# A change to a kernel

A Trainium2 kernel in Tile. Each change is traced through the code before it is run; then its result is given, and at the end why.

## The kernel

This version passes the check below.

~~~python
from contextlib import ExitStack
import concourse.bass as bass
import concourse.tile as tile
from concourse import mybir
from concourse.masks import make_identity
from concourse._compat import with_exitstack
F32 = mybir.dt.float32
AF = mybir.ActivationFunctionType
ALU = mybir.AluOpType
AX = mybir.AxisListType
PSUM = bass.MemoryType.PSUM
P = 128
S = 4096
D = 256
DC = D // P
H = 8
DH = D // H
WIN = 64
F1 = 1024
FC1 = F1 // P
E = 8
FE = 816
FCE = -(-FE // P)
NT = S // P
G = 512
NG = S // G
TG = G // P
EPS = 1e-5
MASKED = -1e30
LOWEST = -3e38
@with_exitstack
def block_kernel(ctx: ExitStack, tc: tile.TileContext, a: dict, out: bass.AP):
    nc = tc.nc
    const = ctx.enter_context(tc.tile_pool(name="const", bufs=1))
    small = ctx.enter_context(tc.tile_pool(name="small", bufs=2))
    accp = ctx.enter_context(tc.tile_pool(name="accp", bufs=1))
    wexp = ctx.enter_context(tc.tile_pool(name="wexp", bufs=2))
    acc = [accp.tile([P, TG, D], F32, tag=f"acc{g}", name=f"acc{g}") for g in range(NG)]
    for g in range(NG):
        nc.sync.dma_start(
            out=acc[g],
            in_=a["x"][g * G : (g + 1) * G, :].rearrange("(t p) d -> p t d", p=P),
        )
    xnT = accp.tile([P, DC, S + 2 * WIN], F32, tag="xnT", name="xnT")
    nc.gpsimd.memset(xnT[:, :, 0:WIN], 0.0)
    nc.gpsimd.memset(xnT[:, :, S + WIN :], 0.0)
    ident = const.tile([P, P], F32, tag="ident", name="ident")
    make_identity(nc, ident)
    def column(name, n):
        t = const.tile([P, n], F32, tag=name, name=name)
        nc.scalar.dma_start(out=t, in_=a[name])
        return t
    def row(name, n=D):
        t = const.tile([P, n], F32, tag=name, name=name)
        nc.scalar.dma_start(out=t, in_=a[name].partition_broadcast(P))
        return t
    def matrix(pool, name, n, chunks):
        t = pool.tile([P, chunks, n], F32, tag=name, name=name)
        nc.scalar.dma_start(out=t, in_=a[name].rearrange("(c p) n -> p c n", p=P))
        return t
    gate_w = matrix(const, "gate_w", E, DC)
    gate_b = row("gate_b", E)
    bq, bk = column("bq", DC), column("bk", DC)
    bv, bo = row("bv"), row("bo")
    gamma, beta = row("gamma"), row("beta")
    b1 = column("b1", FC1)
    up_b, gp_b = column("up_b", E * FCE), column("gp_b", E * FCE)
    tail_b = const.tile([E + 1, D], F32, tag="tail_b", name="tail_b")
    nc.scalar.dma_start(out=tail_b[0:E, :], in_=a["down_b"])
    nc.scalar.dma_start(out=tail_b[E : E + 1, :], in_=a["b2"])
    comb = const.tile([P, NT, E + 1], F32, tag="comb", name="comb")
    nc.vector.memset(comb, 1.0)
    def bcast(ap, n, at):
        shape = list(ap.shape)
        shape.insert(at, n)
        return ap.unsqueeze(at).to_broadcast(shape)
    def rstd_of(mv, n, name):
        ve = small.tile([P, n], F32, tag=f"ve{n}", name=f"ve_{name}")
        nc.vector.tensor_scalar(ve, mv[:, :, 1], EPS, None, ALU.add)
        y = small.tile([P, n], F32, tag=f"y{n}", name=f"y_{name}")
        nc.scalar.activation(y, ve, AF.Sqrt)
        nc.vector.reciprocal(y, y)
        t = small.tile([P, n], F32, tag=f"t{n}", name=f"t_{name}")
        nc.vector.tensor_tensor(t, y, y, ALU.mult)
        nc.vector.tensor_tensor(t, t, ve, ALU.mult)
        nc.vector.tensor_scalar(t, t, -0.5, 1.5, ALU.mult, ALU.add)
        r = small.tile([P, n], F32, tag=f"r{n}", name=f"r_{name}")
        nc.vector.tensor_tensor(r, y, t, ALU.mult)
        return r
    def moments(mv, x, name):
        st = small.tile([P, 6], F32, tag="st", name=f"st_{name}")
        nc.vector.bn_stats(st, x)
        nc.vector.bn_aggr(mv, st)
    def load_expert(e):
        gw = wexp.tile([P, DC, FE], F32, tag="gw", name=f"gw{e}")
        uw = wexp.tile([P, DC, FE], F32, tag="uw", name=f"uw{e}")
        dw = wexp.tile([P, FCE, D], F32, tag="dw", name=f"dw{e}")
        nc.sync.dma_start(out=gw, in_=a["gp_w"][e].rearrange("(c p) f -> p c f", p=P))
        nc.sync.dma_start(out=uw, in_=a["up_w"][e].rearrange("(c p) f -> p c f", p=P))
        whole = FE // P
        nc.sync.dma_start(
            out=dw[:, 0:whole, :],
            in_=a["down_w"][e, 0 : whole * P, :].rearrange("(c p) d -> p c d", p=P),
        )
        nc.sync.dma_start(out=dw[0 : FE - whole * P, whole, :], in_=a["down_w"][e, whole * P :, :])
        return gw, uw, dw
    with tc.tile_pool(name="xnp", bufs=1) as xnp:
        xn = [xnp.tile([P, TG, D], F32, tag=f"xn{g}", name=f"xn{g}") for g in range(NG)]
        mv2 = xnp.tile([P, NT, 2], F32, tag="mv2", name="mv2")
        with ExitStack() as att:
            wqkv = att.enter_context(tc.tile_pool(name="wqkv", bufs=1))
            kv = att.enter_context(tc.tile_pool(name="kv", bufs=2))
            Wq, Wk = matrix(wqkv, "Wq", D, DC), matrix(wqkv, "Wk", D, DC)
            Wv, Wo = matrix(wqkv, "Wv", D, DC), matrix(wqkv, "Wo", D, DC)
            mask = wqkv.tile([P, 4, 2 * P], F32, tag="mask", name="mask")
            nc.gpsimd.memset(mask, 0.0)
            for kind in range(4):
                def keep(base, step, channel, m=mask[:, kind, :]):
                    nc.gpsimd.affine_select(
                        out=m,
                        in_=m,
                        compare_op=ALU.is_ge,
                        fill=MASKED,
                        base=base,
                        pattern=[[step, 2 * P]],
                        channel_multiplier=channel,
                    )
                keep(0, 1, -1)
                keep(2 * WIN, -1, 1)
                if kind == 0:
                    keep(-WIN, 1, 0)
                if kind == 3:
                    keep(2 * P - WIN - 1, -1, 0)
            with (
                tc.tile_pool(name="ps1", bufs=4, space=PSUM) as ps1,
                tc.tile_pool(name="route", bufs=1) as route,
            ):
                for g in range(NG):
                    mv = small.tile([P, TG, 2], F32, tag="mv", name=f"mv{g}")
                    for t in range(TG):
                        moments(mv[:, t, :], acc[g][:, t, :], f"a{g}_{t}")
                    r = rstd_of(mv, TG, f"a{g}")
                    for t in range(TG):
                        nc.vector.tensor_scalar(
                            xn[g][:, t, :],
                            acc[g][:, t, :],
                            mv[:, t, 0:1],
                            r[:, t : t + 1],
                            ALU.subtract,
                            ALU.mult,
                        )
                    for c in range(DC):
                        pt = ps1.tile([P, G], F32, tag="pt", name=f"ptx{g}_{c}")
                        for t in range(TG):
                            nc.tensor.transpose(
                                pt[:, t * P : (t + 1) * P],
                                xn[g][:, t, c * P : (c + 1) * P],
                                ident,
                            )
                        to = xnT[:, c, WIN + g * G : WIN + (g + 1) * G]
                        if c % 2:
                            nc.scalar.copy(to, pt)
                        else:
                            nc.vector.tensor_copy(to, pt)
                    nc.gpsimd.tensor_tensor(xn[g], xn[g], bcast(bo, TG, 1), ALU.add)
                pl = ps1.tile([P, NT, E], F32, tag="pl", name="pl", bufs=1)
                for t in range(NT):
                    for c in range(DC):
                        nc.tensor.matmul(
                            pl[:, t, :],
                            xnT[:, c, WIN + t * P : WIN + (t + 1) * P],
                            gate_w[:, c, :],
                            start=(c == 0),
                            stop=(c == DC - 1),
                        )
                idx = route.tile([P, NT, E], F32, tag="idx", name="idx")
                for e in range(E):
                    nc.gpsimd.memset(idx[:, :, e : e + 1], float(e - E))
                def cube(name):
                    return route.tile([P, NT, E], F32, tag=name, name=name)
                def col(name):
                    return route.tile([P, NT], F32, tag=name, name=name)
                def wide(t):
                    return bcast(t, E, 2)
                lg = cube("lg")
                nc.vector.tensor_tensor(lg, pl, bcast(gate_b, NT, 1), ALU.add)
                m1 = col("m1")
                nc.vector.tensor_reduce(m1, lg, AX.X, ALU.max)
                sc = cube("sc")
                nc.vector.tensor_tensor(sc, lg, wide(m1), ALU.subtract)
                nc.scalar.activation(sc, sc, AF.Exp)
                z = col("z")
                nc.vector.tensor_reduce(z, sc, AX.X, ALU.add)
                nc.vector.reciprocal(z, z)
                nc.vector.tensor_tensor(sc, sc, wide(z), ALU.mult)
                def largest(name, values, most):
                    hot = cube(name)
                    nc.vector.tensor_tensor(hot, values, wide(most), ALU.is_equal)
                    nc.vector.tensor_tensor(hot, hot, idx, ALU.mult)
                    first = col(f"{name}i")
                    nc.vector.tensor_reduce(first, hot, AX.X, ALU.min)
                    nc.vector.tensor_tensor(hot, hot, wide(first), ALU.is_equal)
                    return hot
                hot1 = largest("hot1", lg, m1)
                rest = cube("rest")
                nc.vector.tensor_scalar(rest, hot1, LOWEST, None, ALU.mult)
                nc.vector.tensor_tensor(rest, rest, lg, ALU.add)
                m2 = col("m2")
                nc.vector.tensor_reduce(m2, rest, AX.X, ALU.max)
                hot2 = largest("hot2", rest, m2)
                nc.vector.tensor_tensor(hot1, hot1, hot2, ALU.add)
                nc.vector.tensor_tensor(sc, sc, hot1, ALU.mult)
                tot = col("tot")
                nc.vector.tensor_reduce(tot, sc, AX.X, ALU.add)
                nc.vector.tensor_scalar(tot, tot, 1e-20, None, ALU.add)
                nc.vector.reciprocal(tot, tot)
                nc.vector.tensor_tensor(comb[:, :, 0:E], sc, wide(tot), ALU.mult)
            pss = att.enter_context(tc.tile_pool(name="pss", bufs=2, space=PSUM))
            psm = att.enter_context(tc.tile_pool(name="psm", bufs=2, space=PSUM))
            pso = att.enter_context(tc.tile_pool(name="pso", bufs=2, space=PSUM))
            sp = att.enter_context(tc.tile_pool(name="sp", bufs=3))
            def bank(name):
                return psm.tile([P, G], F32, tag="bank", name=name)
            def project(w, lo, n, name):
                for c in range(DC):
                    pb = bank(f"{name}_{c}")
                    for k in range(DC):
                        nc.tensor.matmul(
                            pb[:, 0:n],
                            w[:, k, c * P : (c + 1) * P],
                            xnT[:, k, lo : lo + n],
                            start=(k == 0),
                            stop=(k == DC - 1),
                        )
                    yield c, pb
            def keys(j):
                lo = j * G
                n = min(G, S + 2 * WIN - lo)
                kt = kv.tile([P, DC, G], F32, tag="kt", name=f"kt{j}", bufs=3)
                for c, pb in project(Wk, lo, n, f"k{j}"):
                    nc.scalar.activation(
                        kt[:, c, 0:n], pb[:, 0:n], AF.Identity, bias=bk[:, c : c + 1]
                    )
                return kt
            def queries(g):
                qt = kv.tile([P, DC, G], F32, tag="qt", name=f"qt{g}")
                for c, pb in project(Wq, WIN + g * G, G, f"q{g}"):
                    nc.vector.tensor_scalar(
                        qt[:, c, :], pb, bq[:, c : c + 1], float(DH) ** -0.5, ALU.add, ALU.mult
                    )
                return qt
            def values(b):
                vt = kv.tile([P, H, DH + 1], F32, tag="vt", name=f"vt{b}", bufs=8)
                pb = bank(f"v{b}")
                for k in range(DC):
                    nc.tensor.matmul(
                        pb[:, 0:D],
                        xnT[:, k, b * P : (b + 1) * P],
                        Wv[:, k, :],
                        start=(k == 0),
                        stop=(k == DC - 1),
                    )
                nc.gpsimd.memset(vt[:, :, DH : DH + 1], 1.0)
                nc.vector.tensor_tensor(
                    vt[:, :, 0:DH],
                    pb[:, 0:D].rearrange("p (h d) -> p h d", h=H),
                    bv.rearrange("p (h d) -> p h d", h=H),
                    ALU.add,
                )
                return vt
            kts, vts = {0: keys(0)}, {0: values(0)}
            def scores(i, hp, qt):
                ps = pss.tile([P, 2, 2, 2 * P], F32, tag="ps", name=f"ps{i}_{hp}")
                for j in range(2):
                    b = i + j
                    spans = [(b, 2)] if b % TG < TG - 1 else [(b, 1), (b + 1, 1)]
                    for first, n in spans:
                        for hh in range(2):
                            h = 2 * hp + hh
                            c, r0 = h // 4, (h % 4) * DH
                            at = (first - b) * P
                            k0 = (first % TG) * P
                            q0 = (b % TG) * P
                            nc.tensor.matmul(
                                ps[:, hh, j, at : at + n * P],
                                qt[r0 : r0 + DH, c, q0 : q0 + P],
                                kts[first // TG][r0 : r0 + DH, c, k0 : k0 + n * P],
                                start=True,
                                stop=True,
                            )
                kind = 0 if i == 0 else 2 if i == NT - 2 else 1
                pr = sp.tile([P, 4, 2 * P], F32, tag="pr", name=f"pr{i}_{hp}")
                for hh in range(2):
                    nc.vector.tensor_tensor(
                        pr[:, 2 * hh : 2 * hh + 2, :], ps[:, hh, :, :], mask[:, kind : kind + 2, :], ALU.add
                    )
                nm = sp.tile([P, 4], F32, tag="nm", name=f"nm{i}_{hp}")
                nc.vector.tensor_reduce(nm, pr, AX.X, ALU.max, negate=True)
                for n in range(4):
                    nc.scalar.activation(
                        pr[:, n, :], pr[:, n, :], AF.Exp, bias=nm[:, n : n + 1]
                    )
                return pr
            def weigh(i, hp, pr, os):
                for hh in range(2):
                    h = 2 * hp + hh
                    pb = bank(f"pT{i}_{h}")
                    for n in range(4):
                        j, k = n // 2, n % 2
                        nc.tensor.transpose(
                            pb[:, n * P : (n + 1) * P],
                            pr[:, 2 * hh + j, k * P : (k + 1) * P],
                            ident,
                        )
                    prT = sp.tile([P, G], F32, tag="prT", name=f"prT{i}_{h}")
                    if hh:
                        nc.scalar.copy(prT, pb)
                    else:
                        nc.vector.tensor_copy(prT, pb)
                    for n in range(4):
                        j, k = n // 2, n % 2
                        nc.tensor.matmul(
                            os[j][:, h, :],
                            prT[:, n * P : (n + 1) * P],
                            vts[i + j + k][:, h, :],
                            start=(k == 0),
                            stop=(k == 1),
                        )
            def finish(i, po):
                g, t = i // TG, i % TG
                rec = sp.tile([P, H], F32, tag="rec", name=f"rec{i}")
                nc.vector.reciprocal(rec, po[:, :, DH])
                o = sp.tile([P, D], F32, tag="o", name=f"o{i}", bufs=2)
                nc.vector.tensor_tensor(
                    o.rearrange("p (h d) -> p h d", h=H),
                    po[:, :, 0:DH],
                    bcast(rec, DH, 2),
                    ALU.mult,
                )
                pb = bank(f"oTp{i}")
                for c in range(DC):
                    nc.tensor.transpose(
                        pb[:, c * P : (c + 1) * P], o[:, c * P : (c + 1) * P], ident
                    )
                oT = sp.tile([P, DC, P], F32, tag="oT", name=f"oT{i}", bufs=2)
                nc.scalar.copy(oT, pb[:, 0:D].rearrange("p (c q) -> p c q", c=DC))
                pw = bank(f"wo{i}")
                for c in range(DC):
                    nc.tensor.matmul(
                        pw[:, 0:D], oT[:, c, :], Wo[:, c, :], start=(c == 0), stop=(c == DC - 1)
                    )
                nc.vector.tensor_tensor(xn[g][:, t, :], pw[:, 0:D], xn[g][:, t, :], ALU.add)
                moments(mv2[:, i, :], xn[g][:, t, :], f"b{i}")
            ahead = None
            for g in range(NG):
                kts[g + 1] = keys(g + 1)
                qt = queries(g)
                for b in range(g * TG + 1, (g + 1) * TG + 1):
                    vts[b] = values(b)
                for i in range(g * TG, (g + 1) * TG, 2):
                    os = [
                        pso.tile([P, H, DH + 1], F32, tag="po", name=f"po{i + j}") for j in range(2)
                    ]
                    for hp in range(H // 2):
                        pr = scores(i, hp, qt)
                        if ahead is not None:
                            weigh(*ahead)
                            if hp == 0:
                                for j in range(2):
                                    finish(i - 2 + j, ahead[3][j])
                        ahead = (i, hp, pr, os)
            weigh(*ahead)
            for j in range(2):
                finish(NT - 2 + j, ahead[3][j])
        psg = ctx.enter_context(tc.tile_pool(name="psg", bufs=2, space=PSUM))
        experts = [load_expert(0), load_expert(1)]
        with ExitStack() as ffn:
            wf = ffn.enter_context(tc.tile_pool(name="wf", bufs=1))
            hf = ffn.enter_context(tc.tile_pool(name="hf", bufs=2))
            W1, W2 = matrix(wf, "W1", F1, DC), matrix(wf, "W2", D, FC1)
            r2 = rstd_of(mv2, NT, "b")
            def hidden(g):
                x2 = xn[g]
                for t in range(TG):
                    i = g * TG + t
                    nc.vector.tensor_scalar(
                        x2[:, t, :],
                        x2[:, t, :],
                        mv2[:, i, 0:1],
                        r2[:, i : i + 1],
                        ALU.subtract,
                        ALU.mult,
                    )
                nc.vector.tensor_tensor(x2, x2, bcast(gamma, TG, 1), ALU.mult)
                nc.gpsimd.tensor_tensor(x2, x2, bcast(beta, TG, 1), ALU.add)
                nc.gpsimd.tensor_tensor(acc[g], acc[g], x2, ALU.add)
                x2T = hf.tile([P, DC, G], F32, tag="x2T", name=f"x2T{g}")
                for c in range(DC):
                    pt = psg.tile([P, G], F32, tag="t", name=f"pt2_{g}_{c}")
                    for t in range(TG):
                        nc.tensor.transpose(
                            pt[:, t * P : (t + 1) * P], x2[:, t, c * P : (c + 1) * P], ident
                        )
                    nc.vector.tensor_copy(x2T[:, c, :], pt)
                pc = psg.tile([P, G], F32, tag="t", name=f"pc{g}")
                for t in range(TG):
                    nc.tensor.transpose(
                        pc[0 : E + 1, t * P : (t + 1) * P], comb[:, g * TG + t, :], ident
                    )
                cT = hf.tile([E + 1, G], F32, tag="cT", name=f"cT{g}")
                nc.vector.tensor_copy(cT, pc[0 : E + 1, :])
                hT = hf.tile([P, FC1, G], F32, tag="hT", name=f"hf{g}")
                for f in range(FC1):
                    ph = psg.tile([P, G], F32, tag="gu"[f % 2], name=f"ph{g}_{f}")
                    for c in range(DC):
                        nc.tensor.matmul(
                            ph,
                            W1[:, c, f * P : (f + 1) * P],
                            x2T[:, c, :],
                            start=(c == 0),
                            stop=(c == DC - 1),
                        )
                    nc.scalar.activation(hT[:, f, :], ph, AF.Gelu, bias=b1[:, f : f + 1])
                return cT, hT
            def second(g, cT, hT):
                for t in range(TG):
                    q = slice(t * P, (t + 1) * P)
                    pd = psg.tile([P, D], F32, tag="d", name=f"pd{g}_{t}")
                    nc.tensor.matmul(pd, cT[:, q], tail_b, start=True, stop=False)
                    for f in range(FC1):
                        nc.tensor.matmul(
                            pd, hT[:, f, q], W2[:, f, :], start=False, stop=(f == FC1 - 1)
                        )
                    nc.vector.tensor_tensor(acc[g][:, t, :], pd, acc[g][:, t, :], ALU.add)
            before = None
            for g in range(NG):
                now = (g, *hidden(g))
                if before is not None:
                    second(*before)
                before = now
            second(*before)
    he = ctx.enter_context(tc.tile_pool(name="he", bufs=2))
    tp = ctx.enter_context(tc.tile_pool(name="tp", bufs=3))
    def glu(e, g, gw, uw):
        hT = he.tile([P, FCE, G], F32, tag="hT", name=f"he{e}_{g}")
        cols = slice(WIN + g * G, WIN + (g + 1) * G)
        for f in range(FCE):
            n = min(P, FE - f * P)
            fs = slice(f * P, f * P + n)
            pg = psg.tile([P, G], F32, tag="g", name=f"pg{e}_{g}_{f}")
            pu = psg.tile([P, G], F32, tag="u", name=f"pu{e}_{g}_{f}")
            for p, w in ((pg, gw), (pu, uw)):
                for c in range(DC):
                    nc.tensor.matmul(
                        p[0:n, :], w[:, c, fs], xnT[:, c, cols], start=(c == 0), stop=(c == DC - 1)
                    )
            at = e * FCE + f
            gs = tp.tile([P, G], F32, tag="gs", name=f"gs{e}_{g}_{f}")
            nc.scalar.activation(gs[0:n, :], pg[0:n, :], AF.Identity, bias=gp_b[0:n, at : at + 1])
            zz = tp.tile([P, G], F32, tag="zz", name=f"zz{e}_{g}_{f}")
            nc.vector.scalar_tensor_tensor(
                zz[0:n, :], pu[0:n, :], up_b[0:n, at : at + 1], gs[0:n, :], ALU.add, ALU.mult
            )
            nc.scalar.activation(hT[0:n, f, :], zz[0:n, :], AF.Silu)
        return hT
    def down(e, g, hT, dw):
        for t in range(TG):
            pd = psg.tile([P, D], F32, tag="d", name=f"pe{e}_{g}_{t}")
            for f in range(FCE):
                n = min(P, FE - f * P)
                nc.tensor.matmul(
                    pd,
                    hT[0:n, f, t * P : (t + 1) * P],
                    dw[0:n, f, :],
                    start=(f == 0),
                    stop=(f == FCE - 1),
                )
            nc.vector.scalar_tensor_tensor(
                acc[g][:, t, :],
                pd,
                comb[:, g * TG + t, e : e + 1],
                acc[g][:, t, :],
                ALU.mult,
                ALU.add,
            )
        if e == E - 1:
            nc.sync.dma_start(
                out=out[g * G : (g + 1) * G, :].rearrange("(t p) d -> p t d", p=P), in_=acc[g]
            )
    before = None
    for e in range(E):
        if e >= len(experts):
            experts.append(load_expert(e))
        gw, uw, dw = experts[e]
        for g in range(NG):
            now = (e, g, glu(e, g, gw, uw), dw)
            if before is not None:
                down(*before)
            before = now
    down(*before)
def kernel(**inputs):
    import numpy as np
    import concourse.bacc as bacc
    from concourse.bass_utils import run_bass_kernel_spmd
    v = {k.replace("L0_attn_", "").replace("L0_ffn_", ""): np.asarray(x) for k, x in inputs.items()}
    def chunks(b, n):
        b = b.reshape(-1, n)
        b = np.pad(b, ((0, 0), (0, -n % P)))
        return b.reshape(-1, P).T
    laid = {
        "x": v["x"].reshape(S, D),
        "Wq": v["Wq"],
        "Wk": v["Wk"],
        "Wv": v["Wv"],
        "Wo": v["Wo"],
        "W1": v["W1"],
        "W2": v["W2"],
        "bq": chunks(v["bq"], D),
        "bk": chunks(v["bk"], D),
        "bv": v["bv"],
        "bo": v["bo"],
        "gamma": v["gamma"],
        "beta": v["beta"],
        "b1": chunks(v["b1"], F1),
        "b2": v["b2"].reshape(1, D),
        "gate_w": v["gate_w"].T,
        "gate_b": v["gate_b"],
        "up_w": v["up_w"].transpose(0, 2, 1),
        "up_b": chunks(v["up_b"], FE),
        "gp_w": v["gp_w"].transpose(0, 2, 1),
        "gp_b": chunks(v["gp_b"], FE),
        "down_w": v["down_w"].transpose(0, 2, 1),
        "down_b": v["down_b"],
    }
    nc = bacc.Bacc("TRN2", target_bir_lowering=False, num_devices=1)
    arrays, args = {}, {}
    for name, x in laid.items():
        x = np.ascontiguousarray(x)
        arrays[f"in_{name}"] = x
        args[name] = nc.dram_tensor(
            f"in_{name}", x.shape, mybir.dt.from_np(x.dtype), kind="ExternalInput"
        ).ap()
    out = nc.dram_tensor("out_0", (S, D), F32, kind="ExternalOutput").ap()
    with tile.TileContext(nc) as tc:
        block_kernel(tc, args, out)
    r = run_bass_kernel_spmd(nc, [arrays], core_ids=[0])
    return r.results[0]["out_0"].reshape(1, S, D)
~~~

## The check

Each version is built for the chip and then run in the instruction-level simulator with its race detector on. The run must end, and the outputs must be finite and agree with the reference within bounds. A version can fail by a data race, a semaphore race, a deadlock, NaN or inf, wrong values, a read of memory that it has not written, or a refusal by the build. The simulator fills memory that was never written with NaN and refuses most reads of bytes that still belong to an earlier tile. Tile gives a tile its slot at its first write; tiles of one tag take their slots in the order in which the code first writes them, while other ready work may be reordered; a deadlock over slots is found when the kernel is built.

## Change 1, to the kernel above

~~~diff
--- before.py
+++ after.py
@@ -5,6 +5,7 @@
 from concourse.masks import make_identity
 from concourse._compat import with_exitstack
 F32 = mybir.dt.float32
+I32 = mybir.dt.int32
 AF = mybir.ActivationFunctionType
 ALU = mybir.AluOpType
 AX = mybir.AxisListType
@@ -25,6 +26,12 @@
 G = 512
 NG = S // G
 TG = G // P
+B = 2 * P
+TB = B // P
+BLOCKS = (2 * S - E) // B + E
+MOST = S // B
+GW, UW, DW, BW = 0, DC * FE, 2 * DC * FE, 2 * DC * FE + FCE * D
+EW = BW + 2 * FCE
 EPS = 1e-5
 MASKED = -1e30
 LOWEST = -3e38
@@ -33,17 +40,14 @@
     nc = tc.nc
     const = ctx.enter_context(tc.tile_pool(name="const", bufs=1))
     small = ctx.enter_context(tc.tile_pool(name="small", bufs=2))
-    accp = ctx.enter_context(tc.tile_pool(name="accp", bufs=1))
     wexp = ctx.enter_context(tc.tile_pool(name="wexp", bufs=2))
-    acc = [accp.tile([P, TG, D], F32, tag=f"acc{g}", name=f"acc{g}") for g in range(NG)]
-    for g in range(NG):
-        nc.sync.dma_start(
-            out=acc[g],
-            in_=a["x"][g * G : (g + 1) * G, :].rearrange("(t p) d -> p t d", p=P),
-        )
-    xnT = accp.tile([P, DC, S + 2 * WIN], F32, tag="xnT", name="xnT")
-    nc.gpsimd.memset(xnT[:, :, 0:WIN], 0.0)
-    nc.gpsimd.memset(xnT[:, :, S + WIN :], 0.0)
+    dram = ctx.enter_context(tc.tile_pool(name="dram", bufs=1, space=bass.MemoryType.DRAM))
+    sent = dram.tile([BLOCKS * B, D], F32, tag="sent", name="sent")
+    done = dram.tile([BLOCKS * B, D], F32, tag="done", name="done")
+    def tokens_out(g):
+        return out[g * G : (g + 1) * G, :].rearrange("(t p) d -> p t d", p=P)
+    def tokens(name, g):
+        return a[name][g * G : (g + 1) * G, :].rearrange("(t p) d -> p t d", p=P)
     ident = const.tile([P, P], F32, tag="ident", name="ident")
     make_identity(nc, ident)
     def column(name, n):
@@ -64,12 +68,14 @@
     bv, bo = row("bv"), row("bo")
     gamma, beta = row("gamma"), row("beta")
     b1 = column("b1", FC1)
-    up_b, gp_b = column("up_b", E * FCE), column("gp_b", E * FCE)
     tail_b = const.tile([E + 1, D], F32, tag="tail_b", name="tail_b")
     nc.scalar.dma_start(out=tail_b[0:E, :], in_=a["down_b"])
     nc.scalar.dma_start(out=tail_b[E : E + 1, :], in_=a["b2"])
     comb = const.tile([P, NT, E + 1], F32, tag="comb", name="comb")
     nc.vector.memset(comb, 1.0)
+    slot = [const.tile([P, NT], I32, tag=f"slot{k}", name=f"slot{k}") for k in range(2)]
+    share = [const.tile([P, NT], F32, tag=f"share{k}", name=f"share{k}") for k in range(2)]
+    expert = const.tile([P, BLOCKS], I32, tag="expert", name="expert")
     def bcast(ap, n, at):
         shape = list(ap.shape)
         shape.insert(at, n)
@@ -91,24 +97,14 @@
         st = small.tile([P, 6], F32, tag="st", name=f"st_{name}")
         nc.vector.bn_stats(st, x)
         nc.vector.bn_aggr(mv, st)
-    def load_expert(e):
-        gw = wexp.tile([P, DC, FE], F32, tag="gw", name=f"gw{e}")
-        uw = wexp.tile([P, DC, FE], F32, tag="uw", name=f"uw{e}")
-        dw = wexp.tile([P, FCE, D], F32, tag="dw", name=f"dw{e}")
-        nc.sync.dma_start(out=gw, in_=a["gp_w"][e].rearrange("(c p) f -> p c f", p=P))
-        nc.sync.dma_start(out=uw, in_=a["up_w"][e].rearrange("(c p) f -> p c f", p=P))
-        whole = FE // P
-        nc.sync.dma_start(
-            out=dw[:, 0:whole, :],
-            in_=a["down_w"][e, 0 : whole * P, :].rearrange("(c p) d -> p c d", p=P),
-        )
-        nc.sync.dma_start(out=dw[0 : FE - whole * P, whole, :], in_=a["down_w"][e, whole * P :, :])
-        return gw, uw, dw
     with tc.tile_pool(name="xnp", bufs=1) as xnp:
         xn = [xnp.tile([P, TG, D], F32, tag=f"xn{g}", name=f"xn{g}") for g in range(NG)]
         mv2 = xnp.tile([P, NT, 2], F32, tag="mv2", name="mv2")
         with ExitStack() as att:
             wqkv = att.enter_context(tc.tile_pool(name="wqkv", bufs=1))
+            xnT = wqkv.tile([P, DC, S + 2 * WIN], F32, tag="xnT", name="xnT")
+            nc.gpsimd.memset(xnT[:, :, 0:WIN], 0.0)
+            nc.gpsimd.memset(xnT[:, :, S + WIN :], 0.0)
             kv = att.enter_context(tc.tile_pool(name="kv", bufs=2))
             Wq, Wk = matrix(wqkv, "Wq", D, DC), matrix(wqkv, "Wk", D, DC)
             Wv, Wo = matrix(wqkv, "Wv", D, DC), matrix(wqkv, "Wo", D, DC)
@@ -133,17 +129,20 @@
                     keep(2 * P - WIN - 1, -1, 0)
             with (
                 tc.tile_pool(name="ps1", bufs=4, space=PSUM) as ps1,
+                tc.tile_pool(name="xin", bufs=2) as xin,
                 tc.tile_pool(name="route", bufs=1) as route,
             ):
                 for g in range(NG):
+                    x = xin.tile([P, TG, D], F32, tag="x", name=f"x{g}")
+                    nc.sync.dma_start(out=x, in_=tokens("x", g))
                     mv = small.tile([P, TG, 2], F32, tag="mv", name=f"mv{g}")
                     for t in range(TG):
-                        moments(mv[:, t, :], acc[g][:, t, :], f"a{g}_{t}")
+                        moments(mv[:, t, :], x[:, t, :], f"a{g}_{t}")
                     r = rstd_of(mv, TG, f"a{g}")
                     for t in range(TG):
                         nc.vector.tensor_scalar(
                             xn[g][:, t, :],
-                            acc[g][:, t, :],
+                            x[:, t, :],
                             mv[:, t, 0:1],
                             r[:, t : t + 1],
                             ALU.subtract,
@@ -162,7 +161,14 @@
                             nc.scalar.copy(to, pt)
                         else:
                             nc.vector.tensor_copy(to, pt)
-                    nc.gpsimd.tensor_tensor(xn[g], xn[g], bcast(bo, TG, 1), ALU.add)
+                ROWS = BLOCKS * B // P
+                Z = 13
+                zero = route.tile([P, Z * D], F32, tag="zero", name="zero")
+                nc.gpsimd.memset(zero, 0.0)
+                for k in range(0, ROWS, Z):
+                    nc.scalar.dma_start(
+                        out=sent.rearrange("(p r) d -> p (r d)", p=P)[:, k * D : (k + Z) * D], in_=zero
+                    )
                 pl = ps1.tile([P, NT, E], F32, tag="pl", name="pl", bufs=1)
                 for t in range(NT):
                     for c in range(DC):
@@ -208,13 +214,115 @@
                 m2 = col("m2")
                 nc.vector.tensor_reduce(m2, rest, AX.X, ALU.max)
                 hot2 = largest("hot2", rest, m2)
-                nc.vector.tensor_tensor(hot1, hot1, hot2, ALU.add)
-                nc.vector.tensor_tensor(sc, sc, hot1, ALU.mult)
+                both = cube("both")
+                nc.vector.tensor_tensor(both, hot1, hot2, ALU.add)
+                nc.vector.tensor_tensor(sc, sc, both, ALU.mult)
                 tot = col("tot")
                 nc.vector.tensor_reduce(tot, sc, AX.X, ALU.add)
                 nc.vector.tensor_scalar(tot, tot, 1e-20, None, ALU.add)
                 nc.vector.reciprocal(tot, tot)
                 nc.vector.tensor_tensor(comb[:, :, 0:E], sc, wide(tot), ALU.mult)
+                PAD = NT // 2
+                run = [
+                    route.tile([P, PAD + NT, E], F32, tag=f"run{k}", name=f"run{k}")
+                    for k in range(2)
+                ]
+                for k in range(2):
+                    nc.gpsimd.memset(run[k][:, 0:PAD, :], 0.0)
+                nc.vector.tensor_copy(run[0][:, PAD:, :], both)
+                step, at = 1, 0
+                while step < NT:
+                    nc.vector.tensor_tensor(
+                        run[1 - at][:, PAD:, :],
+                        run[at][:, PAD:, :],
+                        run[at][:, PAD - step : PAD + NT - step, :],
+                        ALU.add,
+                    )
+                    step, at = 2 * step, 1 - at
+                upto = run[at]
+                count = ps1.tile([P, 2, E], F32, tag="count", name="count", bufs=1)
+                below = route.tile([P, P], F32, tag="below", name="below")
+                ones = route.tile([P, P], F32, tag="ones", name="ones")
+                nc.gpsimd.memset(ones, 1.0)
+                nc.gpsimd.memset(below, 1.0)
+                nc.gpsimd.affine_select(
+                    out=below,
+                    in_=below,
+                    compare_op=ALU.is_gt,
+                    fill=0.0,
+                    base=0,
+                    pattern=[[1, P]],
+                    channel_multiplier=-1,
+                )
+                for k, m in enumerate((below, ones)):
+                    nc.tensor.matmul(
+                        count[:, k, :], m, upto[:, PAD + NT - 1, :], start=True, stop=True
+                    )
+                edge = route.tile([P, MOST], F32, tag="edge", name="edge")
+                for k in range(MOST):
+                    nc.gpsimd.memset(edge[:, k : k + 1], float(k * B))
+                counts = route.tile([P, 2, E], F32, tag="counts", name="counts")
+                nc.vector.tensor_copy(counts, count)
+                more = route.tile([P, E, MOST], F32, tag="more", name="more")
+                nc.vector.tensor_tensor(
+                    more, bcast(counts[:, 1, :], MOST, 2), bcast(edge, E, 1), ALU.is_gt
+                )
+                ends = [
+                    route.tile([P, E + E], F32, tag=f"ends{k}", name=f"ends{k}") for k in range(2)
+                ]
+                for k in range(2):
+                    nc.gpsimd.memset(ends[k][:, 0:E], 0.0)
+                nc.vector.tensor_reduce(ends[0][:, E:], more, AX.X, ALU.add)
+                step, at = 1, 0
+                while step < E:
+                    nc.vector.tensor_tensor(
+                        ends[1 - at][:, E:],
+                        ends[at][:, E:],
+                        ends[at][:, E - step : 2 * E - step],
+                        ALU.add,
+                    )
+                    step, at = 2 * step, 1 - at
+                end = ends[at]
+                base = route.tile([P, E], F32, tag="base", name="base")
+                nc.vector.scalar_tensor_tensor(
+                    base, end[:, E - 1 : 2 * E - 1], float(B), counts[:, 0, :], ALU.mult, ALU.add
+                )
+                place = cube("place")
+                nc.vector.tensor_tensor(place, upto[:, PAD:, :], both, ALU.subtract)
+                nc.vector.tensor_tensor(place, place, bcast(base, NT, 1), ALU.add)
+                for k, hot in enumerate((hot1, hot2)):
+                    at_k = cube(f"at{k}")
+                    nc.vector.tensor_tensor(at_k, hot, place, ALU.mult)
+                    slot_f = col(f"slot_f{k}")
+                    nc.vector.tensor_reduce(slot_f, at_k, AX.X, ALU.add)
+                    nc.vector.tensor_copy(slot[k], slot_f)
+                    of_k = cube(f"of{k}")
+                    nc.vector.tensor_tensor(of_k, hot, comb[:, :, 0:E], ALU.mult)
+                    nc.vector.tensor_reduce(share[k], of_k, AX.X, ALU.add)
+                number = route.tile([P, BLOCKS], F32, tag="number", name="number")
+                for k in range(BLOCKS):
+                    nc.gpsimd.memset(number[:, k : k + 1], float(k))
+                ended = route.tile([P, BLOCKS, E - 1], F32, tag="ended", name="ended")
+                nc.vector.tensor_tensor(
+                    ended,
+                    bcast(number, E - 1, 2),
+                    bcast(end[:, E : 2 * E - 1], BLOCKS, 1),
+                    ALU.is_ge,
+                )
+                expert_f = route.tile([P, BLOCKS], F32, tag="expert_f", name="expert_f")
+                nc.vector.tensor_reduce(expert_f, ended, AX.X, ALU.add)
+                nc.vector.tensor_copy(expert, expert_f)
+                for g in range(NG):
+                    for t in range(TG):
+                        i = g * TG + t
+                        for k in range(2):
+                            nc.gpsimd.indirect_dma_start(
+                                out=sent,
+                                out_offset=bass.IndirectOffsetOnAxis(ap=slot[k][:, i : i + 1], axis=0),
+                                in_=xn[g][:, t, :],
+                                in_offset=None,
+                            )
+                    nc.gpsimd.tensor_tensor(xn[g], xn[g], bcast(bo, TG, 1), ALU.add)
             pss = att.enter_context(tc.tile_pool(name="pss", bufs=2, space=PSUM))
             psm = att.enter_context(tc.tile_pool(name="psm", bufs=2, space=PSUM))
             pso = att.enter_context(tc.tile_pool(name="pso", bufs=2, space=PSUM))
@@ -373,13 +481,90 @@
             for j in range(2):
                 finish(NT - 2 + j, ahead[3][j])
         psg = ctx.enter_context(tc.tile_pool(name="psg", bufs=2, space=PSUM))
-        experts = [load_expert(0), load_expert(1)]
+        with ExitStack() as moe:
+            he = moe.enter_context(tc.tile_pool(name="he", bufs=2))
+            tp = moe.enter_context(tc.tile_pool(name="tp", bufs=3))
+            def begin(b):
+                e = nc.sync.value_load(expert[0:1, b : b + 1], min_val=0, max_val=E - 1)
+                w = wexp.tile([P, EW], F32, tag="w", name=f"w{b}")
+                nc.sync.dma_start(
+                    out=w, in_=a["experts"][bass.ds(e, 1), :, :].rearrange("e p n -> p (e n)")
+                )
+                x = he.tile([P, TB, D], F32, tag="xs", name=f"xs{b}")
+                nc.sync.dma_start(
+                    out=x, in_=sent[b * B : (b + 1) * B, :].rearrange("(t p) d -> p t d", p=P)
+                )
+                pt = psg.tile([P, DC, B], F32, tag="t", name=f"pts{b}")
+                for c in range(DC):
+                    for t in range(TB):
+                        nc.tensor.transpose(
+                            pt[:, c, t * P : (t + 1) * P], x[:, t, c * P : (c + 1) * P], ident
+                        )
+                xT = he.tile([P, DC, B], F32, tag="xsT", name=f"xsT{b}")
+                nc.vector.tensor_copy(xT, pt)
+                return w, xT
+            def glu(b, w, xT):
+                hT = he.tile([P, FCE, B], F32, tag="hT", name=f"he{b}")
+                for f in range(FCE):
+                    n = min(P, FE - f * P)
+                    pg = psg.tile([P, B], F32, tag="g", name=f"pg{b}_{f}")
+                    pu = psg.tile([P, B], F32, tag="u", name=f"pu{b}_{f}")
+                    for p, at in ((pg, GW), (pu, UW)):
+                        for c in range(DC):
+                            lo = at + c * FE + f * P
+                            nc.tensor.matmul(
+                                p[0:n, :],
+                                w[:, lo : lo + n],
+                                xT[:, c, :],
+                                start=(c == 0),
+                                stop=(c == DC - 1),
+                            )
+                    gb, ub = BW + f, BW + FCE + f
+                    gs = tp.tile([P, B], F32, tag="gs", name=f"gs{b}_{f}")
+                    nc.scalar.activation(
+                        gs[0:n, :], pg[0:n, :], AF.Identity, bias=w[0:n, gb : gb + 1]
+                    )
+                    zz = tp.tile([P, B], F32, tag="zz", name=f"zz{b}_{f}")
+                    nc.vector.scalar_tensor_tensor(
+                        zz[0:n, :], pu[0:n, :], w[0:n, ub : ub + 1], gs[0:n, :], ALU.add, ALU.mult
+                    )
+                    nc.scalar.activation(hT[0:n, f, :], zz[0:n, :], AF.Silu)
+                return hT
+            def down(b, w, hT):
+                y = he.tile([P, TB, D], F32, tag="y", name=f"y{b}")
+                for t in range(TB):
+                    pd = psg.tile([P, D], F32, tag="d", name=f"pe{b}_{t}")
+                    for f in range(FCE):
+                        n = min(P, FE - f * P)
+                        nc.tensor.matmul(
+                            pd,
+                            hT[0:n, f, t * P : (t + 1) * P],
+                            w[0:n, DW + f * D : DW + (f + 1) * D],
+                            start=(f == 0),
+                            stop=(f == FCE - 1),
+                        )
+                    nc.vector.tensor_copy(y[:, t, :], pd)
+                nc.scalar.dma_start(
+                    out=done[b * B : (b + 1) * B, :].rearrange("(t p) d -> p t d", p=P), in_=y
+                )
+            before = None
+            for b in range(BLOCKS):
+                w, xT = begin(b)
+                now = (b, w, glu(b, w, xT))
+                if before is not None:
+                    down(*before)
+                before = now
+            down(*before)
         with ExitStack() as ffn:
             wf = ffn.enter_context(tc.tile_pool(name="wf", bufs=1))
             hf = ffn.enter_context(tc.tile_pool(name="hf", bufs=2))
+            accp = ffn.enter_context(tc.tile_pool(name="accp", bufs=3))
+            got = ffn.enter_context(tc.tile_pool(name="got", bufs=8))
             W1, W2 = matrix(wf, "W1", F1, DC), matrix(wf, "W2", D, FC1)
             r2 = rstd_of(mv2, NT, "b")
             def hidden(g):
+                acc = accp.tile([P, TG, D], F32, tag="acc", name=f"acc{g}")
+                nc.sync.dma_start(out=acc, in_=tokens("x", g))
                 x2 = xn[g]
                 for t in range(TG):
                     i = g * TG + t
@@ -393,7 +578,7 @@
                     )
                 nc.vector.tensor_tensor(x2, x2, bcast(gamma, TG, 1), ALU.mult)
                 nc.gpsimd.tensor_tensor(x2, x2, bcast(beta, TG, 1), ALU.add)
-                nc.gpsimd.tensor_tensor(acc[g], acc[g], x2, ALU.add)
+                nc.gpsimd.tensor_tensor(acc, acc, x2, ALU.add)
                 x2T = hf.tile([P, DC, G], F32, tag="x2T", name=f"x2T{g}")
                 for c in range(DC):
                     pt = psg.tile([P, G], F32, tag="t", name=f"pt2_{g}_{c}")
@@ -421,8 +606,8 @@
                             stop=(c == DC - 1),
                         )
                     nc.scalar.activation(hT[:, f, :], ph, AF.Gelu, bias=b1[:, f : f + 1])
-                return cT, hT
-            def second(g, cT, hT):
+                return acc, cT, hT
+            def second(g, acc, cT, hT):
                 for t in range(TG):
                     q = slice(t * P, (t + 1) * P)
                     pd = psg.tile([P, D], F32, tag="d", name=f"pd{g}_{t}")
@@ -431,7 +616,20 @@
                         nc.tensor.matmul(
                             pd, hT[:, f, q], W2[:, f, :], start=False, stop=(f == FC1 - 1)
                         )
-                    nc.vector.tensor_tensor(acc[g][:, t, :], pd, acc[g][:, t, :], ALU.add)
+                    nc.vector.tensor_tensor(acc[:, t, :], pd, acc[:, t, :], ALU.add)
+                    i = g * TG + t
+                    for k in range(2):
+                        y = got.tile([P, D], F32, tag="got", name=f"got{i}_{k}")
+                        nc.gpsimd.indirect_dma_start(
+                            out=y,
+                            out_offset=None,
+                            in_=done,
+                            in_offset=bass.IndirectOffsetOnAxis(ap=slot[k][:, i : i + 1], axis=0),
+                        )
+                        nc.vector.scalar_tensor_tensor(
+                            acc[:, t, :], y, share[k][:, i : i + 1], acc[:, t, :], ALU.mult, ALU.add
+                        )
+                nc.sync.dma_start(out=tokens_out(g), in_=acc)
             before = None
             for g in range(NG):
                 now = (g, *hidden(g))
@@ -439,65 +637,6 @@
                     second(*before)
                 before = now
             second(*before)
-    he = ctx.enter_context(tc.tile_pool(name="he", bufs=2))
-    tp = ctx.enter_context(tc.tile_pool(name="tp", bufs=3))
-    def glu(e, g, gw, uw):
-        hT = he.tile([P, FCE, G], F32, tag="hT", name=f"he{e}_{g}")
-        cols = slice(WIN + g * G, WIN + (g + 1) * G)
-        for f in range(FCE):
-            n = min(P, FE - f * P)
-            fs = slice(f * P, f * P + n)
-            pg = psg.tile([P, G], F32, tag="g", name=f"pg{e}_{g}_{f}")
-            pu = psg.tile([P, G], F32, tag="u", name=f"pu{e}_{g}_{f}")
-            for p, w in ((pg, gw), (pu, uw)):
-                for c in range(DC):
-                    nc.tensor.matmul(
-                        p[0:n, :], w[:, c, fs], xnT[:, c, cols], start=(c == 0), stop=(c == DC - 1)
-                    )
-            at = e * FCE + f
-            gs = tp.tile([P, G], F32, tag="gs", name=f"gs{e}_{g}_{f}")
-            nc.scalar.activation(gs[0:n, :], pg[0:n, :], AF.Identity, bias=gp_b[0:n, at : at + 1])
-            zz = tp.tile([P, G], F32, tag="zz", name=f"zz{e}_{g}_{f}")
-            nc.vector.scalar_tensor_tensor(
-                zz[0:n, :], pu[0:n, :], up_b[0:n, at : at + 1], gs[0:n, :], ALU.add, ALU.mult
-            )
-            nc.scalar.activation(hT[0:n, f, :], zz[0:n, :], AF.Silu)
-        return hT
-    def down(e, g, hT, dw):
-        for t in range(TG):
-            pd = psg.tile([P, D], F32, tag="d", name=f"pe{e}_{g}_{t}")
-            for f in range(FCE):
-                n = min(P, FE - f * P)
-                nc.tensor.matmul(
-                    pd,
-                    hT[0:n, f, t * P : (t + 1) * P],
-                    dw[0:n, f, :],
-                    start=(f == 0),
-                    stop=(f == FCE - 1),
-                )
-            nc.vector.scalar_tensor_tensor(
-                acc[g][:, t, :],
-                pd,
-                comb[:, g * TG + t, e : e + 1],
-                acc[g][:, t, :],
-                ALU.mult,
-                ALU.add,
-            )
-        if e == E - 1:
-            nc.sync.dma_start(
-                out=out[g * G : (g + 1) * G, :].rearrange("(t p) d -> p t d", p=P), in_=acc[g]
-            )
-    before = None
-    for e in range(E):
-        if e >= len(experts):
-            experts.append(load_expert(e))
-        gw, uw, dw = experts[e]
-        for g in range(NG):
-            now = (e, g, glu(e, g, gw, uw), dw)
-            if before is not None:
-                down(*before)
-            before = now
-    down(*before)
 def kernel(**inputs):
     import numpy as np
     import concourse.bacc as bacc
@@ -507,6 +646,19 @@
         b = b.reshape(-1, n)
         b = np.pad(b, ((0, 0), (0, -n % P)))
         return b.reshape(-1, P).T
+    def rows(m, n):
+        m = np.pad(m, ((0, 0), (0, -m.shape[1] % P), (0, 0)))
+        return m.reshape(E, -1, P, n).transpose(0, 2, 1, 3).reshape(E, P, -1)
+    experts = np.concatenate(
+        [
+            rows(v["gp_w"].transpose(0, 2, 1), FE),
+            rows(v["up_w"].transpose(0, 2, 1), FE),
+            rows(v["down_w"].transpose(0, 2, 1), D),
+            rows(v["gp_b"][:, :, None], 1),
+            rows(v["up_b"][:, :, None], 1),
+        ],
+        axis=2,
+    )
     laid = {
         "x": v["x"].reshape(S, D),
         "Wq": v["Wq"],
@@ -525,11 +677,7 @@
         "b2": v["b2"].reshape(1, D),
         "gate_w": v["gate_w"].T,
         "gate_b": v["gate_b"],
-        "up_w": v["up_w"].transpose(0, 2, 1),
-        "up_b": chunks(v["up_b"], FE),
-        "gp_w": v["gp_w"].transpose(0, 2, 1),
-        "gp_b": chunks(v["gp_b"], FE),
-        "down_w": v["down_w"].transpose(0, 2, 1),
+        "experts": experts,
         "down_b": v["down_b"],
     }
     nc = bacc.Bacc("TRN2", target_bir_lowering=False, num_devices=1)
~~~

### Trace

1. The hunks, in order.
 - Constants: B=256, TB=2, BLOCKS=(8192-8)//256+8=31+8=39, MOST=16, GW/UW/DW/BW=0/1632/3264/5056, EW=5070.
 - Head: resident `acc` is gone; DRAM tiles `sent` and `done` are [9984, 256].
 - Const: expert biases leave; `slot0/1`, `share0/1` and `expert` arrive. `load_expert` is removed.
 - Attention: `xnT` moves to `wqkv`; `x` comes through `xin`, bufs 2; the bias add moves later.
 - Routing: `zero` fills `sent`; prefix sums, tag `count` in PSUM, slots, block experts, then scatters.
 - MoE: blocks with tags `w`, `xs`, `xsT`, `hT`, `y`, and PSUM tags `t/g/u/d`.
 - FFN: `acc` has bufs 3, `got` bufs 8; gathers and the output store move here.
 - Host: one packed `experts` array.

2. SBUF is tightest while `route` is open. In bytes per partition: const about 7600, small about 1400, `w` 2×20280=40560, xnp 33024. `wqkv` is 33792+8192+4096=46080, kv 12288+8192+8448=28928, xin 8192. Route holds twelve cubes 12288, columns 1024, zero 13312, run 3072, below/ones 1024, and about 2250 for the rest, near 32970. The sum is near 198800, against the 208 KiB (212992) that the Trainium skill's SBUF page calls usable. It fits with about 14 KB left. The FFN phase is lower: W1/W2 16384, hf 45056, acc 12288, got 8192 above about 82600.

3. PSUM: ps1 takes 4+1+1=6 banks. Later psg takes two each of t, g, u and d, which is 8; `pt` [P,2,256] fp32 is exactly 2 KiB. `pss/psm/pso` stay at 8. Does the second `count` matmul, with start=True in the same bank, spoil the first? The PSUM page says only bits are cleared, not data, and each group is a single matmul on disjoint columns. Both results survive.

4. Is `sent` fully defined? ROWS=78, and k=0,13,26,39,52,65 gives the last slice rows 65..77 of each partition's 78. All 9984 rows become zero. Scatters then overwrite some. Both name the same DRAM tile, so the tracked write-after-write applies; `begin` reads rows of that tile after the scatters. The DMA page says queue order alone is insufficient, but Tile places completion waits on tracked tile dependencies.

5. Are the prefix sums right? `run[0][:, PAD:]` gets `both`; steps 1, 2, 4, 8, 16 read from PAD-step, at the last trip index 0. Both pads are memset. After five trips `at` is 1, and `upto` is inclusive over 32 token tiles. `below` keeps 1 where j-p>0, so as lhsT it sums partitions under the output partition; `ones` sums all. Place is upto-both plus base, an exclusive rank ordered by partition and then by tile. Ranks within an expert are distinct.

6. Block boundaries: `more` counts k with count > 256k for k=0..15, which is ceil(count/256), including count 4096 → 16 and count 0 → 0. `ends` scans with steps 1, 2, 4 over zeroed pads; `end[:, E-1:2E-1]` starts with the pad zero, so it is exclusive. Total blocks are at most floor((8192+8·255)/256)=39. The largest slot is at most 9983. No index leaves `sent` or `done`.

7. Expert number: `ended` compares b against seven ends and sums them. Block 0 with end[0]=4 gives 0; an empty expert's equal end is skipped by is_ge; an unused tail block gives 7. The range 0..7 matches `min_val=0, max_val=E - 1`. Unused blocks process finite zeros plus biases, and no slot points at them.

8. Does removing the in-place update of `hot1` matter? `both` is a new cube, and hot1 and hot2 stay one-hot: idx is -8..-1, so non-hot zero never equals the minimum. The masked sum gives exact integers below 2^24, copied into int32. `share` reads `comb` after its write.

9. Scatter destinations: within one DMA, 128 tokens with one hot each get distinct slots by step 5, so the unique-index warning is met. The source is xn before the `bo` add, matching what xnT held. The GpSimd add on the same xn is ordered after the scatters' reads by the tracked tile. `finish` later needs xn+bo, and that add is issued before it.

10. Weight packing: gp/up reshape to (E,128,2·816), so `lo = at + c * FE + f * P` picks the right columns. f=6 has n=48, ending at column 816 of the chunk. Down is padded to 896 rows, giving 7·256=1792 columns, and biases occupy 7+7. The widths total 5070. The DMA of `experts[ds(e,1)]` becomes [P, 5070], matching `w`. Biases at BW+f and BW+7+f agree with host order. The original shape of `gp_b` is not printed; `[:, :, None]` needs [E, FE].

11. Slots in the MoE loop: trip b writes `w{b}` into the slot of w{b-2}, last read by down(b-2), which trip b-1 writes earlier in the code. The same holds for `hT`. For b=0 and 1 the slots are free; b=38 needs down(36), written in trip 37. `y` has two buffers and its store is independent. No cycle appears.

12. Could `value_load` on sync stall or overrun registers? Each of 39 loads is ready once `expert` is written, while its weight DMA waits for a slot. If the scheduler hoists many loads, their registers live long. bacc allocates registers; its limit is not printed. This remains a risk rather than a finding.

13. MoE arithmetic: `xT` [P,2,256] is copied from four transposes covering the whole bank. GLU writes hT[0:n] and down reads only [0:n], so the 80 idle partitions of chunk 6 are never touched. `y` has both halves written before the store, and all 39 blocks write `done`.

14. FFN: hidden(g) takes `acc` g, and second(g-1) follows; two are live among three slots. Each gather fills `y` [P,256] from `done` after every store to that tile. Two scalar_tensor_tensor calls add share·y with a [P,1] fp32 scalar, all in SBUF. The output store follows all four t updates. cT row E still comes from comb's memset of 1.0, so b2 is included, and down_b is weighted by comb as before.

15. Engine legality: GpSimd touches only SBUF or DRAM; casting uses VectorE; indirect DMA is on GpSimd, as the DMA page requires. `is_gt` in affine_select and the whole DRAM tile as an indirect operand rest on the builder, whose code is not printed.

16. No failing step was found. The riskiest new access is the gather from `done` through `slot`, closed by the 39-block bound and by `down` writing every block. The remaining doubt is a build refusal over register use or operand form, then values. The forecast is a pass.

Verdict before the run: it passes the check (chance of passing: 77 in 100).

### Result

The version passed the check. It also gave the right result on a Trainium2 chip.

## Why change 1 passed

A near version produced NaN or inf:

~~~text
NonfiniteError: sent_66 has 14848 nan elements, 22.65625%
~~~

From that version to this one:

~~~diff
--- before.py
+++ after.py
@@ -162,4 +162,12 @@
                         else:
                             nc.vector.tensor_copy(to, pt)
+                ROWS = BLOCKS * B // P
+                Z = 13
+                zero = route.tile([P, Z * D], F32, tag="zero", name="zero")
+                nc.gpsimd.memset(zero, 0.0)
+                for k in range(0, ROWS, Z):
+                    nc.scalar.dma_start(
+                        out=sent.rearrange("(p r) d -> p (r d)", p=P)[:, k * D : (k + Z) * D], in_=zero
+                    )
                 pl = ps1.tile([P, NT, E], F32, tag="pl", name="pl", bufs=1)
                 for t in range(NT):
~~~

Each expert's region in `sent` is rounded up to whole blocks of 256 rows, while the scatters write just 2·4096=8192 of the 9984 rows. The other 1792 rows are padding, yet `begin` loads every block whole through `sent[b * B : (b + 1) * B, :]`. They must therefore be written first. The zero fill does this: six DMAs of 13 rows cover all 78 rows per partition, 128·78=9984. The scatters name the same tile and come later, so Tile's tracking orders them behind the fill.

The near version differs in the lack of this fill. Its message counts 14848 NaN elements, which is 58 rows of 256. The stated 22.65625% is 58/256, so the array checked was one 256-row block with 198 filled rows. That is likely the block load of `sent` in `begin`; the message does not name the instruction.

The deciding rule is the check's: memory never written holds NaN. The slots never point at padding rows, so whether stale finite bytes there would alter a chip output was not run. The passing version was right on the chip.

The trace in hindsight. The forecast was right. Step 4 decided it, asking whether `sent` is fully defined and recounting 78 rows and 9984 in total; step 7 adds that unused blocks process "finite zeros". Step 16 ranks the gather from `done` as riskiest, while the near version broke at padding in `sent`. The pass settles, for this build, the register doubt of step 12 and the operand forms of step 15, both of which rested on builder code not printed. It also settles the unprinted shape of `gp_b` in step 10.

To carry over. When a change sends rows into a padded DRAM buffer and later loads whole blocks of it, count the rows written against the rows loaded, and find the write that covers the padding.
